# A change to a kernel

A Trainium2 kernel in Tile for eight cores. Each change is traced through the code before it is run; then its result is given, and at the end why.

## The inputs

From the reference program:

~~~python
kernel_name = 'mk_hybrid_d1_jaxref_r4_a27b57'
~~~

The reference program's inputs, by name, type and shape, before any split over the cores:

~~~text
L0_attn_a_x: bfloat16 [8, 512, 256]
L0_attn_a_Wq: bfloat16 [256, 256]
L0_attn_a_Wkv: bfloat16 [256, 256]
L0_attn_a_Wo: bfloat16 [256, 256]
L0_attn_a_bo: bfloat16 [256]
L0_attn_a_Wo0: bfloat16 [256, 256]
L0_attn_a_bo0: bfloat16 [256]
L0_attn_b_Wr: bfloat16 [256, 256]
L0_attn_b_Wk: bfloat16 [256, 256]
L0_attn_b_Wv: bfloat16 [256, 256]
L0_attn_b_Wg: bfloat16 [256, 256]
L0_attn_b_Wt: bfloat16 [256, 256]
L0_attn_b_Wa: bfloat16 [256, 256]
L0_attn_b_Wb: bfloat16 [256, 256]
L0_attn_b_Wo: bfloat16 [256, 256]
L0_attn_b_conv_w: bfloat16 [256, 1, 4]
L0_attn_b_base_decay: bfloat16 [256]
L0_attn_b_ln_weight: bfloat16 [256]
L0_ffn_w_up: bfloat16 [1024, 256]
L0_ffn_w_down: bfloat16 [256, 1024]
~~~

## The kernel

This version passes the check below. Parts that the changes do not touch are left out, as marked.

~~~python
import numpy as np
import ml_dtypes
import concourse.bass as bass
from concourse import mybir
from concourse.kernels.custom_comms.mesh import tile_mesh_allgather_device
A = mybir.AluOpType
F = mybir.ActivationFunctionType
X = mybir.AxisListType.X
f32 = mybir.dt.float32
# ... lines 10 to 16 stand in the diff
    a = ap.unsqueeze(axis)
    shape = list(a.shape)
    shape[axis] = n
    return a.to_broadcast(shape)
def _consts():
    p = np.arange(128)
    same = (p[:, None] // 16 == p[None, :] // 16).astype(np.float32)
    ident = np.eye(128, dtype=np.float32)
    ext = np.zeros((128, 16, 128), np.float32)
    for i in range(16):
        ext[:, i, :] = same * (p[None, :] % 16 == i)
# ... lines 28 to 41 left out
    first = b16(np.concatenate([ident, irep, masks.reshape(128, -1)], 1))
    late = b16(np.concatenate([-same, same / 16, ident * ehi, ident * (eps - ehi), np.ones((128, 128)), ext.reshape(128, -1)], 1))
    rot = np.concatenate([np.cos(fr), np.sin(fr), hm], 1).astype(np.float32)
    return first, late, rot
def kernel(tc, ins, outs):
    nc = tc.nc
    W = {k.replace("L0_", ""): v[:] for k, v in ins.items()}
    out = outs[0]
    first_np, late_np, rot_np = _consts()
    first_d = nc.inline_tensor(first_np, name="c_first")
# ... lines 52 to 57 stand in the diff
        early = ExitStack()
        ep = early.enter_context(tc.sbuf_pool(name="ep", bufs=1))
        xr = ep.tile([128, 4, 256], bf, name="xr")
        nc.sync.dma_start(out=xr[:], in_=W["attn_a_x"][0].rearrange("(a p) d -> p a d", p=128))
        wq = ep.tile([128, 2, 2, 256], bf, name="wq")
        nc.sync.dma_start(out=wq[:, 1], in_=W["attn_a_Wkv"].rearrange("(a p) d -> p a d", p=128))
        nc.sync.dma_start(out=wq[:, 0], in_=W["attn_a_Wq"].rearrange("(a p) d -> p a d", p=128))
        cf = cp.tile([128, first_np.shape[1]], bf, name="cf")
        nc.sync.dma_start(out=cf[:], in_=first_d[:, :])
        rot = ep.tile([128, rot_np.shape[1]], f32, name="rot")
        nc.sync.dma_start(out=rot[:], in_=rot_d[:, :])
        cl = cp.tile([128, late_np.shape[1]], bf, name="cl")
        tu = ep.tile([128, 2, 1024], bf, name="tu")
        td = ep.tile([128, 8, 256], bf, name="td")
        wbT = cp.tile([128, 8, 2, 256], bf, name="wbT")
# ... lines 73 to 75 left out
        for j, nm in enumerate(("Wb", "Wa", "Wv", "Wk", "Wt", "Wr", "Wg", "Wo")):
            nc.sync.dma_start_transpose(out=wbT[:, j], in_=W["attn_b_" + nm])
        wo = ep.tile([128, 2, 2, 256], bf, name="wo")
        for j, nm in enumerate(("attn_a_Wo0", "attn_a_Wo")):
# ... lines 80 to 89 left out
        lnw = cp.tile([128, 256], bf, name="lnw")
        nc.gpsimd.dma_start(out=lnw[:], in_=W["attn_b_ln_weight"].unsqueeze(0).to_broadcast([128, 256]))
        ident = cf[:, 0:128]
        irep = cf[0:64, 128:256]
        masks = cf[0:64, 256:1280].rearrange("p (m k) -> p m k", m=2)
        nblk, blk16, eI, eI2, ones = (cl[:, k * 128:(k + 1) * 128] for k in range(5))
        ext = cl[:, 640:640 + 2048].rearrange("p (i m) -> p i m", i=16)
# ... lines 97 to 101 left out
        def transposes(ps_pool, dst, srcs, eng):
# ... lines 103 to 106 left out
            src = pt[:, 0:n * 128]
            if len(dst.shape) == 3:
                src = src.rearrange("p (a b) -> p a b", a=dst.shape[1])
            if eng == "v":
                nc.vector.tensor_copy(out=dst, in_=src)
            else:
                nc.scalar.copy(out=dst, in_=src)
        def stats(xin):
            mv = sm.tile([128, 4, 2], f32, name="mv")
            st = sm.tile([128, 4, 6], f32, name="st")
            for t in range(4):
                nc.vector.bn_stats(out=st[:, t], in_=xin[:, t])
                nc.vector.bn_aggr(out=mv[:, t], in_=st[:, t])
            return mv
        def normalize(pool, xin, mv, r, nm):
            xn = pool.tile([128, 4, 256], bf, name=nm)
            for t in range(4):
                nc.vector.tensor_scalar(out=xn[:, t], in0=xin[:, t], scalar1=mv[:, t, 0:1], scalar2=r[:, t:t + 1], op0=A.subtract, op1=A.mult)
            return xn
        def to_T(pool, ps_pool, xn, nm):
            xT = pool.tile([128, 2, 512], bf, name=nm)
            for a in range(2):
                transposes(ps_pool, xT[:, a], [xn[:, t, a * 128:(a + 1) * 128] for t in range(4)], "v" if a else "s")
            return xT
# ... lines 131 to 136 stand in the diff
            ap = es.enter_context(tc.sbuf_pool(name="ap", bufs=1))
            aw = es.enter_context(tc.sbuf_pool(name="aw", bufs=3))
            ps = es.enter_context(tc.psum_pool(name="ps", bufs=2))
            pss = es.enter_context(tc.psum_pool(name="pss", bufs=4))
            pso = es.enter_context(tc.psum_pool(name="pso", bufs=2))
            mv = stats(xr)
            r = sm.tile([128, 4], f32, name="lnr")
            nc.scalar.activation(out=r[:], in_=mv[:, :, 1], func=F.Sqrt, bias=EPS5)
            nc.vector.reciprocal(out=r[:], in_=r[:])
            xn = normalize(ap, xr, mv, r, "xna")
            xT = to_T(ap, ps, xn, "xTa")
# ... lines 148 to 150 left out
            nc.vector.tensor_scalar(out=rv[:, :, 0], in0=wv[:, :, 1], scalar1=-1.0, scalar2=None, op0=A.mult)
            nc.vector.tensor_copy(out=rv[:, :, 1], in_=wv[:, :, 0])
            qk = []
            for m in (1, 0):
                dst = ap.tile([128, 2, 512], bf, name=f"qk{m}")
                for g in range(2):
                    tt = []
                    for wsrc, tab in ((wq, cos), (wrot, sin)):
                        p_ = pss.tile([128, 512], f32, name="s_ps")
                        for a in range(2):
                            nc.tensor.matmul(p_[:], wsrc[:, m, a, g * 128:(g + 1) * 128], xT[:, a], start=(a == 0), stop=(a == 1))
                        t_ = aw.tile([128, 512], f32, name="rt")
# ... lines 163 to 168 left out
            for g in range(2):
                for h in range(8):
                    src = qT[:, g].rearrange("p (s q) -> p s q", s=8)
# ... lines 172 to 177 left out
            for nm, src, dst_ in (("u", tu, wuT), ("d", td, wdT)):
                fl, dst = src[:].rearrange("p a b -> p (a b)"), dst_[:].rearrange("p a b -> p (a b)")
                ac = ap.tile([128, 1], f32, name="ac" + nm)
                nc.scalar.activation(out=dst, in_=fl, func=F.Abs, accum_out=ac[:])
                p_ = pss.tile([128, 512], f32, name="s_ps")
# ... lines 183 to 220 left out
                    P = aw.tile([128, 4, 128], bf, name="P")
# ... lines 222 to 243 left out
        def ffn(xin, xout, tag):
            with ExitStack() as es:
                fp = es.enter_context(tc.sbuf_pool(name="fp" + tag, bufs=1))
                fw = es.enter_context(tc.sbuf_pool(name="fw" + tag, bufs=3))
                ps = es.enter_context(tc.psum_pool(name="fps" + tag, bufs=2))
                pso = es.enter_context(tc.psum_pool(name="fpo" + tag, bufs=1))
                mv = stats(xin)
                l = sm.tile([128, 4], f32, name="lnl")
                nc.scalar.activation(out=l[:], in_=mv[:, :, 1], func=F.Sqrt)
                vr = sm.tile([128, 4], f32, name="vr")
                nc.scalar.activation(out=vr[:], in_=mv[:, :, 1], func=F.Sqrt, bias=EPS5)
                r = sm.tile([128, 4], f32, name="ffr")
                nc.vector.scalar_tensor_tensor(out=r[:], in0=vr[:], scalar=1e-8, in1=l[:], op0=A.mult, op1=A.add)
                nc.vector.reciprocal(out=r[:], in_=r[:])
                xn = normalize(fp, xin, mv, r, "xnf")
                xT = to_T(fp, ps, xn, "xTf")
                hT = fp.tile([128, 8, 512], bf, name="hT")
                ssq = pso.tile([128, 4], f32, name="ssq")
                for f in range(8):
                    p_ = ps.tile([128, 512], f32, name="pp")
                    for a in range(2):
                        nc.tensor.matmul(p_[:], wuT[:, a, f * 128:(f + 1) * 128], xT[:, a], start=(a == 0), stop=(a == 1))
                    nc.scalar.activation(out=hT[:, f], in_=p_[:], func=F.Gelu)
                    h2 = fw.tile([128, 512], bf, name="h2")
                    nc.vector.tensor_tensor(out=h2[:], in0=hT[:, f], in1=hT[:, f], op=A.mult)
                    for t in range(4):
                        nc.tensor.matmul(ssq[:, t:t + 1], h2[:, t * 128:(t + 1) * 128], ones[:, 0:1], start=(f == 0 and t == 0), stop=(f == 7 and t == 3), skip_group_check=True)
                sc = sm.tile([128, 4], f32, name="fsc")
                nc.scalar.activation(out=sc[:], in_=ssq[:], func=F.Sqrt, scale=1.0 / 1024)
                nc.vector.tensor_scalar(out=sc[:], in0=sc[:], scalar1=1e-8, scalar2=None, op0=A.add)
                nc.vector.reciprocal(out=sc[:], in_=sc[:])
                for t in range(4):
                    p_ = ps.tile([128, 512], f32, name="pp")
                    for f in range(8):
                        nc.tensor.matmul(p_[:, 0:256], hT[:, f, t * 128:(t + 1) * 128], wdT[:, f], start=(f == 0), stop=(f == 7))
                    nc.vector.scalar_tensor_tensor(out=xout[:, t], in0=p_[:, 0:256], scalar=sc[:, t:t + 1], in1=xin[:, t], op0=A.mult, op1=A.add)
        ffn(x1, x2, "1")
        early.close()
        L, WU, S = 58, 48, 8
        T = L + WU
        CHUNKS = (0, 10, 22, 34, 46, 58)
        NFILL = 1
        C = 2 * S
        with ExitStack() as es:
            bp = es.enter_context(tc.sbuf_pool(name="bp", bufs=1))
            KK = bp.tile([128, L, 9, 2], bf, name="KK")
            BB = bp.tile([128, L, 9, 2], bf, name="BB")
            rT = bp.tile([128, 2, 512], bf, name="rT")
            gT = bp.tile([128, 2, 512], bf, name="gT")
            kL = bp.tile([128, L, 9, 2], bf, name="kL")
            vL = bp.tile([128, L, 9, 2], bf, name="vL")
            wL = bp.tile([128, L, 9, 2], bf, name="wL")
            KV = bp.tile([128, 16, L, 18], bf, name="KV")
            WR = bp.tile([128, 16, L, 18], bf, name="WR")
            xg = bp.tile([128, 4, 256], f32, name="xg")
            kd = nc.dram_tensor("kd", [2, 128, L, 18], bf)
            for t_ in (kL, vL, wL):
                nc.gpsimd.memset(t_[:, WU:L, 8, :], 0.0)
            with ExitStack() as e2:
                pp = e2.enter_context(tc.sbuf_pool(name="pp", bufs=1))
                pw = e2.enter_context(tc.sbuf_pool(name="pw", bufs=2))
                ps = e2.enter_context(tc.psum_pool(name="bps", bufs=2))
                mv = stats(x2)
                r = sm.tile([128, 4], f32, name="bR")
                nc.scalar.activation(out=r[:], in_=mv[:, :, 1], func=F.Sqrt, bias=EPS5)
                nc.vector.reciprocal(out=r[:], in_=r[:])
                xn = normalize(pp, x2, mv, r, "xnb")
                xT = pp.tile([128, 2, 515], bf, name="xTb")
                nc.vector.memset(xT[:, :, 0:3], 0.0)
                for a in range(2):
                    transposes(ps, xT[:, a, 3:515], [xn[:, t, a * 128:(a + 1) * 128] for t in range(4)], "v" if a else "s")
                def proj(j, g):
                    p_ = ps.tile([128, 512], f32, name="pp")
                    for a in range(2):
                        nc.tensor.matmul(p_[:], wbT[:, j, a, g * 128:(g + 1) * 128], xT[:, a, 3:515], start=(a == 0), stop=(a == 1))
                    return p_
                def perm(ap_, dst, g):
                    nt = 8 * L
                    yield ap_[:, 0:nt].rearrange("p (s l) -> p l s", l=L), dst[:, :, 0:8, g], lambda o: o[:, 0:nt].rearrange("p (s l) -> p l s", l=L)
                    yield ap_[:, nt:512], dst[:, 0:512 - nt, 8, g], lambda o: o[:, nt:512]
                ebd = pp.tile([128, 2], f32, name="ebd")
                nc.scalar.activation(out=ebd[:], in_=bd[:], func=F.Exp, scale=-1.0)
                for g in range(2):
                    p_ = proj(4, g)
# ... lines 328 to 334 left out
                    p_ = proj(3, g)
                    for src, dst, _ in perm(p_[:], kL, g):
                        nc.scalar.copy(out=dst, in_=src)
                    p_ = proj(2, g)
# ... lines 339 to 342 left out
                for lo, hi in zip(CHUNKS, CHUNKS[1:]):
                    for k, t_ in enumerate((KV, WR)):
                        for h in range(8):
                            src = bcast(kd[k, h * 16:(h + 1) * 16, lo:hi].rearrange("i l c -> i (l c)"), 16, 0)
                            (nc.sync if h % 2 else nc.sync).dma_start(out=t_[h * 16:(h + 1) * 16, :, lo:hi].rearrange("p i l c -> p i (l c)"), in_=src)
                for g in range(2):
                    p_ = proj(0, g)
# ... lines 350 to 354 left out
                    for src, dst, v_ in perm(p2[:], BB, g):
                        nc.vector.tensor_tensor(out=dst, in0=src, in1=v_(kf[:]), op=A.mult)
                    for j, dst in ((5, rT), (6, gT)):
                        p_ = proj(j, g)
                        th = pw.tile([128, 512], f32, name="th")
                        nc.scalar.activation(out=th[:], in_=p_[:], func=F.Tanh, scale=0.5)
                        nc.gpsimd.tensor_scalar(out=dst[:, g], in0=th[:], scalar1=0.5, scalar2=0.5, op0=A.mult, op1=A.add)
                dg = pp.tile([128, 2, 4, 128], bf, name="dg")
                cs = pp.tile([128, 2, 4], f32, name="cs")
                nc.vector.tensor_scalar(out=cs[:], in0=cw[:], scalar1=0.1, scalar2=None, op0=A.mult)
                for a in range(2):
                    for k in range(4):
                        nc.gpsimd.tensor_scalar(out=dg[:, a, k], in0=ident, scalar1=cs[:, a, k:k + 1], scalar2=None, op0=A.mult)
                for t in range(4):
                    p_ = ps.tile([128, 512], f32, name="pp")
                    for a in range(2):
                        for k in range(4):
                            nc.tensor.matmul(p_[:, a * 128:(a + 1) * 128], xT[:, a, t * 128 + k:t * 128 + k + 128], dg[:, a, k], start=(k == 0), stop=(k == 3))
# ... lines 373 to 621 stand in the diff
            (nc.sync, nc.scalar)[b % 2].dma_start(out=out[b].rearrange("(a p) d -> p a d", p=128), in_=every[:, b].rearrange("p (a d) -> p a d", a=4))
~~~

## The check

Each version is built for the chip and then run in the instruction-level simulator with its race detector on. The run must end, and the outputs must be finite and agree with the reference within bounds. A version can fail by a data race, a semaphore race, a deadlock, NaN or inf, wrong values, a read of memory that it has not written, or a refusal by the build. The simulator fills memory that was never written with NaN and refuses most reads of bytes that still belong to an earlier tile. Tile gives a tile its slot at its first write; tiles of one tag take their slots in the order in which the code first writes them, while other ready work may be reordered; a deadlock over slots is found when the kernel is built.

## Change 1, to the kernel above

~~~diff
--- before.py
+++ after.py
@@ -10,7 +10,8 @@
 bf = mybir.dt.bfloat16
 u16 = mybir.dt.uint16
 NEG = -1.0e30
-HTOL2, HMAX = 0.25e10, 573.0
+HTOL, HMAX = 0.5e5, 573.0
+GROUPS = (0, 16, 30, 42, 50, 54)
 def input_shard_spec():
     return {"L0_attn_a_x": (("core_a", "core_b", "hbm"), None, None)}
 def bcast(ap, n, axis):
@@ -52,6 +53,7 @@
     late_d = nc.inline_tensor(late_np, name="c_late")
     rot_d = nc.inline_tensor(rot_np, name="c_rot")
     from contextlib import ExitStack
+    from types import SimpleNamespace
     with ExitStack() as top:
         cp = top.enter_context(tc.sbuf_pool(name="cp", bufs=1))
         sm = top.enter_context(tc.sbuf_pool(name="sm", bufs=2))
@@ -131,6 +133,7 @@
         x1 = ep.tile([128, 4, 256], f32, name="x1")
         x2 = cp.tile([128, 4, 256], f32, name="x2")
         x3 = cp.tile([128, 4, 256], f32, name="x3")
+        mine = cp.tile([128, 4, 256], bf, name="mine")
         wuT = cp.tile([128, 2, 1024], bf, name="wuT")
         wdT = cp.tile([128, 8, 256], bf, name="wdT")
         with ExitStack() as es:
@@ -373,249 +376,271 @@
                     nc.vector.tensor_tensor(out=xg[:, t], in0=p_[:, 0:256], in1=xn[:, t], op=A.add)
                     nc.gpsimd.tensor_tensor(out=xg[:, t], in0=xg[:, t], in1=x2[:, t], op=A.add)
             oT = bp.tile([128, 2, 512], bf, name="oTb")
+            keep = bp.tile([128, 6, 16, C], bf, name="keep")
+            env = SimpleNamespace()
+            E_ = mybir.EngineType
+            ENGINES = {E_.PE, E_.DVE, E_.Activation, E_.Pool}
+            def scan_pools(es_, tag, first):
+                env.hp = es_.enter_context(tc.sbuf_pool(name="hp" + tag, bufs=1))
+                env.hr = es_.enter_context(tc.sbuf_pool(name="hr" + tag, bufs=2))
+                env.sw = es_.enter_context(tc.sbuf_pool(name="sw" + tag, bufs=3))
+                pp_ = es_.enter_context(tc.psum_pool(name="sp" + tag, bufs=1))
+                if first:
+                    env.H0 = env.hp.tile([128, 2, WU, 16, 8], bf, name="H0")
+                env.warm = pp_.tile([128, 512], f32, name="warm")
+                env.Pt = [pp_.tile([128, 16, 8], f32, name=f"P{x}") for x in range(2)]
+                env.Ut = [pp_.tile([128, 16, 8], f32, name=f"U{x}") for x in range(2)]
+                env.Qt = [pp_.tile([128, 2, 16, 8], f32, name=f"Q{x}") for x in range(2)]
+                env.xt = pp_.tile([128, 2, 256], f32, name="xt")
+            def kv_unit(ch, i, n=1):
+                lo, hi = CHUNKS[ch:ch + 2]
+                v = KV[:, i:i + n, lo:hi].rearrange("p i l c -> p i (l c)")
+                nc.vector.tensor_tensor(out=v, in0=v, in1=bcast(vL[:, lo:hi].rearrange("p l s g -> p (l s g)"), n, 1), op=A.mult)
+            def col(tile_, x, tau):
+                q, l = divmod(tau, L)
+                return tile_[:, :, l, 2 * q + 8 * x:2 * q + 8 * x + 8]
+            def colb(tile_, x, tau):
+                q, l = divmod(tau, L)
+                return bcast(tile_[:, l].rearrange("p s g -> p (s g)")[:, 2 * q + 8 * x:2 * q + 8 * x + 8], 16, 1)
+            def extract(Hu, Hd, n, parts):
+                for k, H in enumerate((Hu, Hd)):
+                    for i in range(16):
+                        yield "pe"
+                        rhs = H(i)
+                        o_ = env.xt[:, k, 0:n]
+                        if len(rhs.shape) == 4:
+                            o_ = o_.rearrange("p (a l c) -> p a l c", a=2, c=8)
+                        else:
+                            o_ = o_.rearrange("p (l c) -> p l c", c=2)
+                        nc.tensor.matmul(o_, ext[:, i], rhs, start=(i == 0), stop=(i == 15), skip_group_check=True)
+                rd = env.hp.tile([128, 256], f32, name="rd")
+                for k in range(0, n, 28):
+                    yield "dve"
+                    nc.vector.reciprocal(out=rd[:, k:min(n, k + 28)], in_=env.xt[:, 1, k:min(n, k + 28)])
+                yield "dve"
+                of = env.hp.tile([128, 256], f32, name="of")
+                nc.vector.scalar_tensor_tensor(out=of[:, 0:n], in0=env.xt[:, 0, 0:n], scalar=16e-5, in1=rd[:, 0:n], op0=A.mult, op1=A.mult)
+                for src, dst, rr in parts(of[:, 0:n]):
+                    yield "dve"
+                    nc.vector.tensor_tensor(out=dst, in0=src, in1=rr, op=A.mult)
+            def parts0(of):
+                for g in range(2):
+                    yield of.rearrange("p (l g) -> p g l", g=2)[:, g], oT[:, g, 0:WU], rT[:, g, 0:WU]
+            def parts1(k, n):
+                def f(of):
+                    for g in range(2):
+                        v = lambda t_: t_[:, g, WU:512].rearrange("p (a s l) -> p a s l", a=2, l=L)[:, :, :, k:k + n]
+                        o = of.rearrange("p (a l s g) -> p g a s l", a=2, s=4, g=2)[:, g]
+                        yield o, v(oT), v(rT)
+                return f
+            class Side:
+                def __init__(self):
+                    self.q, self.kind = [], None
+                def add(self, gen):
+                    self.q.append(gen)
+                    if len(self.q) == 1:
+                        self.kind = next(gen)
+                def go(self, kind, n=1):
+                    k = 0
+                    while self.q and k < n and (kind is None or self.kind == kind):
+                        try:
+                            self.kind = next(self.q[0])
+                        except StopIteration:
+                            self.q.pop(0)
+                            self.kind = next(self.q[0]) if self.q else None
+                        k += 1
+                    return k
+            class Stream:
+                def __init__(self, x, u, ed):
+                    self.x, self.u, self.ed = x, u, ed
+                    self.dprev = None
+                def t(self, nm, dt=bf):
+                    return env.sw.tile([128, 16, 8], dt, name=f"{nm}{self.x}")[:]
+            def run(t0, t1, ust, edst, first):
+                side, hist = Side(), {}
+                todo = [(ch, i) for ch in range(1, 5) for i in range(16)] if first else []
+                st = [Stream(x, ust[x], edst[x]) for x in range(2)]
+                def ring(k, x, tau):
+                    g = max(k_ for k_ in range(len(GROUPS)) if GROUPS[k_] <= tau - WU)
+                    if g not in hist:
+                        hist[g] = (env.hr.tile([128, 2, 16, 16, 8], bf, name="HU"), env.hr.tile([128, 2, 16, 16, 8], bf, name="HD"))
+                    return hist[g][k][:, x, tau - WU - GROUPS[g]]
+                def place(k, s_, tau, nm):
+                    if tau >= WU:
+                        return ring(k, s_.x, tau)
+                    if first and s_.x == 0:
+                        return env.H0[:, k, tau]
+                    return s_.t(nm)
+                def rescale(tau):
+                    return tau % 4 == 3 and tau - 1 > t0
+                def kv_at(s_, tau):
+                    return s_.kv if rescale(tau) else col(KV, s_.x, tau)
+                def half(X, tau, Y, ytau):
+                    go = X is not None and tau < t1
+                    fin = Y is not None and ytau < t1
+                    if X is not None:
+                        sq = X.t("sq")
+                        fresh = tau > t0
+                        if fresh:
+                            X.u = place(0, X, tau, "u")
+                        nc.scalar.activation(out=sq, in_=env.Ut[X.x][:] if fresh else X.u, func=F.Square)
+                        if fresh:
+                            nc.scalar.copy(out=X.u, in_=env.Ut[X.x][:])
+                        if rescale(tau):
+                            edr = X.t("edr")
+                            nc.vector.tensor_tensor(out=edr, in0=X.ed, in1=X.rho, op=A.mult)
+                            X.ed = edr
+                    if Y is not None:
+                        Dp = env.Qt[Y.x][:, 1]
+                        nc.tensor.matmul(Dp, ident, Y.ed, start=True, stop=False, skip_group_check=True)
+                        nc.tensor.matmul(Dp, ident, Y.sr, start=False, stop=True, skip_group_check=True)
+                        edo = place(1, Y, ytau, "ed")
+                        nc.scalar.activation(out=edo, in_=Dp, func=F.Copy, scale=1e-5)
+                        Y.ed = edo
+                    if X is not None:
+                        Q = env.Qt[X.x][:, 0]
+                        nc.tensor.matmul(Q, blk16, sq, start=True, stop=True, skip_group_check=True)
+                        X.sr = X.t("sr")
+                        nc.scalar.activation(out=X.sr, in_=Q, func=F.Sqrt)
+                    if fin:
+                        dk = Y.t("dk")
+                        nc.vector.tensor_tensor(out=dk, in0=Y.sr, in1=kv_at(Y, ytau + 1), op=A.mult)
+                        pb = Y.t("pb")
+                        nc.vector.tensor_tensor(out=pb, in0=env.Pt[Y.x][:], in1=Y.bb if rescale(ytau + 1) else colb(BB, Y.x, ytau + 1), op=A.mult)
+                        U = env.Ut[Y.x]
+                        nc.tensor.matmul(U[:], ident, Y.z, start=True, stop=False)
+                        nc.tensor.matmul(U[:], ident, Y.ws, start=False, stop=False)
+                        nc.tensor.matmul(U[:], ident, dk, start=False, stop=False)
+                        nc.tensor.matmul(U[:], ident, pb, start=False, stop=True)
+                    if go:
+                        m = X.t("m")
+                        nc.vector.tensor_tensor(out=m, in0=X.u, in1=colb(KK, X.x, tau + 1), op=A.mult)
+                        nc.tensor.matmul(env.Pt[X.x][:], nblk, m, start=True, stop=True)
+                    if go and rescale(tau + 2):
+                        rt = X.t("rho", u16)
+                        nc.vector.tensor_scalar(out=rt, in0=X.ed.bitcast(u16), scalar1=-1.0, scalar2=30376.0, op0=A.mult, op1=A.add)
+                        X.rho, X.wr, X.kv = rt.bitcast(bf), X.t("wr"), X.t("kv")
+                        nc.vector.tensor_tensor(out=X.wr, in0=X.rho, in1=col(WR, X.x, tau + 2), op=A.mult)
+                        nc.vector.tensor_tensor(out=X.kv, in0=X.rho, in1=col(KV, X.x, tau + 2), op=A.mult)
+                        busy = True
+                    else:
+                        busy = False
+                    if go and rescale(tau + 1):
+                        X.bb = X.t("bb")
+                        nc.vector.tensor_tensor(out=X.bb, in0=X.rho, in1=colb(BB, X.x, tau + 1), op=A.mult)
+                    if todo and tau >= CHUNKS[todo[0][0] - 1] and tau >= 1 and not busy:
+                        kv_unit(*todo.pop(0))
+                    elif not busy:
+                        side.go("dve")
+                    if go:
+                        X.ws, X.z = X.t("ws"), X.t("z")
+                        nc.gpsimd.tensor_tensor(out=X.ws, in0=X.u, in1=X.wr if rescale(tau + 1) else col(WR, X.x, tau + 1), op=A.mult)
+                        nc.gpsimd.tensor_tensor(out=X.z, in0=X.ed, in1=kv_at(X, tau + 1), op=A.mult)
+                    k = side.go("pe", 4)
+                    if X is not None:
+                        for _ in range(NFILL - k):
+                            nc.tensor.matmul(env.warm[:, 0:128], blk16, sq, start=True, stop=True)
+                    if X is not None and (tau == t1 or (first and tau == WU - 1)):
+                        o = 0 if tau < t1 else 3
+                        for j, t_ in enumerate((X.u, X.ed)):
+                            nc.gpsimd.tensor_copy(out=keep[:, o + j, :, 8 * X.x:8 * X.x + 8], in_=t_)
+                    if Y is not None:
+                        if (first and ytau == WU - 1) or ytau == t1:
+                            nc.gpsimd.tensor_copy(out=keep[:, 2 if ytau < t1 else 5, :, 8 * Y.x:8 * Y.x + 8], in_=edo)
+                    if Y is not None and Y.x == 1:
+                        if first and ytau == WU - 1:
+                            side.add(extract(lambda i: env.H0[:, 0, :, i, 0:2], lambda i: env.H0[:, 1, :, i, 0:2], 2 * WU, parts0))
+                        for k, (lo, hi) in enumerate(zip(GROUPS, GROUPS[1:] + (L,))):
+                            if ytau - WU == hi - 1:
+                                hu, hd = hist[k]
+                                n = hi - lo
+                                side.add(extract(lambda i, hu=hu, n=n: hu[:, :, 0:n, i, :], lambda i, hd=hd, n=n: hd[:, :, 0:n, i, :], 16 * n, parts1(lo, n)))
+                for tau in range(t0, t1 + 1):
+                    half(st[0], tau, st[1] if tau > t0 else None, tau - 1)
+                    half(st[1], tau, st[0], tau)
+                half(None, t1, st[1], t1)
+                side.go(None, 1000)
+            def handoff_flag(tag, ps_, eng):
+                ck = bp.tile([128, 3, 16, C - 2], f32, name="ck")
+                lo, hi = keep[:, :, :, 0:C - 2], keep[:, :, :, 2:C]
+                tt = lambda o, a, b, op: eng.tensor_tensor(out=ck[:, o], in0=a, in1=b, op=op)
+                tt(0, hi[:, 0], lo[:, 5], A.mult)
+                tt(1, lo[:, 3], hi[:, 2], A.mult)
+                tt(2, hi[:, 2], lo[:, 5], A.mult)
+                tt(0, ck[:, 0], ck[:, 1], A.subtract)
+                eng.tensor_scalar(out=ck[:, 2], in0=ck[:, 2], scalar1=HTOL, scalar2=None, op0=A.mult)
+                tt(2, ck[:, 2], ck[:, 2], A.mult)
+                tt(1, ck[:, 0], ck[:, 0], A.mult)
+                nc.vector.tensor_tensor(out=ck[:, 1], in0=ck[:, 1], in1=ck[:, 2], op=A.is_gt)
+                fl = bp.tile([128, 2], f32, name="fl")
+                nc.vector.tensor_reduce(out=fl[:, 0:1], in_=ck[:, 1].rearrange("p i c -> p (i c)"), op=A.add, axis=X)
+                nc.vector.tensor_reduce(out=ck[:, 0, :, 0:2], in_=ck[:, 1].rearrange("p i (s g) -> p i g s", g=2), op=A.add, axis=X)
+                nc.vector.tensor_reduce(out=fl[:, 1:2], in_=ck[:, 0, :, 0:2], op=A.max, axis=mybir.AxisListType.XY)
+                nc.vector.tensor_scalar(out=fl[:, 1:2], in0=fl[:, 1:2], scalar1=2.5, scalar2=1e5, op0=A.is_gt, op1=A.mult)
+                fb = bp.tile([128, 1], bf, name="fb")
+                nc.vector.tensor_tensor(out=fb[:], in0=fl[:, 0:1], in1=fl[:, 1:2], op=A.add)
+                p_ = ps_.tile([128, 1], f32, name="fp" + tag)
+                nc.tensor.matmul(p_[:], ones, fb[:], start=True, stop=True)
+                fi = bp.tile([1, 1], mybir.dt.int32, name="fi" + tag)
+                nc.vector.tensor_scalar(out=fi[:], in0=p_[0:1, 0:1], scalar1=HMAX, scalar2=None, op0=A.is_gt)
+                return fi
+            def load_flag(fi):
+                return nc.values_load(fi[0:1, 0:1], min_val=0, max_val=1)
+            def redo():
+                fu = env.hp.tile([128, 2, 2, 16, 8], bf, name="fu")
+                for k in range(2):
+                    nc.vector.tensor_copy(out=keep[:, k, :, 2:C], in_=keep[:, 3 + k, :, 0:C - 2])
+                    for x in range(2):
+                        nc.vector.tensor_copy(out=fu[:, k, x], in_=keep[:, k, :, 8 * x:8 * x + 8])
+                nc.vector.tensor_copy(out=keep[:, 2, :, 2:C], in_=keep[:, 5, :, 0:C - 2])
+                with tc.manual_schedule(engines=ENGINES):
+                    run(WU - 1, T - 1, (fu[:, 0, 0], fu[:, 0, 1]), (fu[:, 1, 0], fu[:, 1, 1]), False)
+            def output(tag):
+                with ExitStack() as e2:
+                    pw = e2.enter_context(tc.sbuf_pool(name="ow" + tag, bufs=2))
+                    ps = e2.enter_context(tc.psum_pool(name="ops" + tag, bufs=2))
+                    og = pw.tile([128, 2, 512], bf, name="og")
+                    nc.vector.tensor_tensor(out=og[:], in0=oT[:], in1=gT[:], op=A.mult)
+                    for t in range(4):
+                        p_ = ps.tile([128, 512], f32, name="pp")
+                        for g in range(2):
+                            nc.tensor.matmul(p_[:, 0:256], og[:, g, t * 128:(t + 1) * 128], wbT[:, 7, g], start=(g == 0), stop=(g == 1))
+                        jk = pw.tile([128, 256], f32, name="jk")
+                        ss = pw.tile([128, 1], f32, name="ss")
+                        nc.scalar.activation(out=jk[:], in_=p_[:, 0:256], func=F.Square, accum_out=ss[:])
+                        nc.scalar.activation(out=ss[:], in_=ss[:], func=F.Sqrt, scale=1.0 / 256)
+                        nc.vector.tensor_scalar(out=ss[:], in0=ss[:], scalar1=1e-6, scalar2=None, op0=A.add)
+                        nc.vector.reciprocal(out=ss[:], in_=ss[:])
+                        y = pw.tile([128, 256], f32, name="y")
+                        nc.vector.scalar_tensor_tensor(out=y[:], in0=p_[:, 0:256], scalar=ss[:], in1=lnw[:], op0=A.mult, op1=A.mult)
+                        nc.vector.tensor_tensor(out=x3[:, t], in0=y[:], in1=xg[:, t], op=A.add)
+                ffn(x3, mine, tag)
             with ExitStack() as e2:
-                hp_ = e2.enter_context(tc.sbuf_pool(name="hp", bufs=1))
-                hr = e2.enter_context(tc.sbuf_pool(name="hr", bufs=2))
-                sw = e2.enter_context(tc.sbuf_pool(name="sw", bufs=3))
-                ps1 = e2.enter_context(tc.psum_pool(name="sp1", bufs=1))
-                H0 = hp_.tile([128, 2, WU, 16, 8], bf, name="H0")
-                keep = hp_.tile([128, 6, 16, C], bf, name="keep")
-                warm = ps1.tile([128, 512], f32, name="warm")
-                Pt = [ps1.tile([128, 16, 8], f32, name=f"P{x}") for x in range(2)]
-                Ut = [ps1.tile([128, 16, 8], f32, name=f"U{x}") for x in range(2)]
-                Qt = [ps1.tile([128, 2, 16, 8], f32, name=f"Q{x}") for x in range(2)]
-                xt = ps1.tile([128, 2, 256], f32, name="xt")
-                def kv_unit(ch, i, n=1):
-                    lo, hi = CHUNKS[ch:ch + 2]
-                    v = KV[:, i:i + n, lo:hi].rearrange("p i l c -> p i (l c)")
-                    nc.vector.tensor_tensor(out=v, in0=v, in1=bcast(vL[:, lo:hi].rearrange("p l s g -> p (l s g)"), n, 1), op=A.mult)
-                def col(tile_, x, tau):
-                    q, l = divmod(tau, L)
-                    return tile_[:, :, l, 2 * q + 8 * x:2 * q + 8 * x + 8]
-                def colb(tile_, x, tau):
-                    q, l = divmod(tau, L)
-                    return bcast(tile_[:, l].rearrange("p s g -> p (s g)")[:, 2 * q + 8 * x:2 * q + 8 * x + 8], 16, 1)
-                def extract(Hu, Hd, n, parts):
-                    for k, H in enumerate((Hu, Hd)):
-                        for i in range(16):
-                            yield "pe"
-                            rhs = H(i)
-                            o_ = xt[:, k, 0:n]
-                            if len(rhs.shape) == 4:
-                                o_ = o_.rearrange("p (a l c) -> p a l c", a=2, c=8)
-                            else:
-                                o_ = o_.rearrange("p (l c) -> p l c", c=2)
-                            nc.tensor.matmul(o_, ext[:, i], rhs, start=(i == 0), stop=(i == 15), skip_group_check=True)
-                    rd = hp_.tile([128, 256], f32, name="rd")
-                    for k in range(0, n, 22):
-                        yield "dve"
-                        nc.vector.reciprocal(out=rd[:, k:min(n, k + 22)], in_=xt[:, 1, k:min(n, k + 22)])
-                    yield "dve"
-                    of = hp_.tile([128, 256], f32, name="of")
-                    nc.vector.scalar_tensor_tensor(out=of[:, 0:n], in0=xt[:, 0, 0:n], scalar=16e-5, in1=rd[:, 0:n], op0=A.mult, op1=A.mult)
-                    for src, dst, rr in parts(of[:, 0:n]):
-                        yield "dve"
-                        nc.vector.tensor_tensor(out=dst, in0=src, in1=rr, op=A.mult)
-                def parts0(of):
-                    for g in range(2):
-                        yield of.rearrange("p (l g) -> p g l", g=2)[:, g], oT[:, g, 0:WU], rT[:, g, 0:WU]
-                def parts1(k, n):
-                    def f(of):
-                        for g in range(2):
-                            v = lambda t_: t_[:, g, WU:512].rearrange("p (a s l) -> p a s l", a=2, l=L)[:, :, :, k * 16:k * 16 + n]
-                            o = of.rearrange("p (a l s g) -> p g a s l", a=2, s=4, g=2)[:, g]
-                            for a in range(2):
-                                yield o[:, a], v(oT)[:, a], v(rT)[:, a]
-                    return f
-                class Side:
-                    def __init__(self):
-                        self.q, self.kind = [], None
-                    def add(self, gen):
-                        self.q.append(gen)
-                        if len(self.q) == 1:
-                            self.kind = next(gen)
-                    def go(self, kind, n=1):
-                        k = 0
-                        while self.q and k < n and (kind is None or self.kind == kind):
-                            try:
-                                self.kind = next(self.q[0])
-                            except StopIteration:
-                                self.q.pop(0)
-                                self.kind = next(self.q[0]) if self.q else None
-                            k += 1
-                        return k
-                class Stream:
-                    def __init__(self, x, u, ed):
-                        self.x, self.u, self.ed = x, u, ed
-                        self.dprev = None
-                    def t(self, nm, dt=bf):
-                        return sw.tile([128, 16, 8], dt, name=f"{nm}{self.x}")[:]
-                def run(t0, t1, ust, edst, first):
-                    side, hist = Side(), {}
-                    todo = [(ch, i) for ch in range(1, 5) for i in range(16)] if first else []
-                    st = [Stream(x, ust[x], edst[x]) for x in range(2)]
-                    def ring(k, x, tau):
-                        g = (tau - WU) // 16
-                        if g not in hist:
-                            hist[g] = (hr.tile([128, 2, 16, 16, 8], bf, name="HU"), hr.tile([128, 2, 16, 16, 8], bf, name="HD"))
-                        return hist[g][k][:, x, (tau - WU) % 16]
-                    def place(k, s_, tau, nm):
-                        if tau >= WU:
-                            return ring(k, s_.x, tau)
-                        if first and s_.x == 0:
-                            return H0[:, k, tau]
-                        return s_.t(nm)
-                    def rescale(tau):
-                        return tau % 4 == 3 and tau - 1 > t0
-                    def kv_at(s_, tau):
-                        return s_.kv if rescale(tau) else col(KV, s_.x, tau)
-                    def half(X, tau, Y, ytau):
-                        go = X is not None and tau < t1
-                        fin = Y is not None and ytau < t1
-                        if X is not None:
-                            sq = X.t("sq")
-                            fresh = tau > t0
-                            if fresh:
-                                X.u = place(0, X, tau, "u")
-                            nc.scalar.activation(out=sq, in_=Ut[X.x][:] if fresh else X.u, func=F.Square)
-                            if fresh:
-                                nc.scalar.copy(out=X.u, in_=Ut[X.x][:])
-                            if rescale(tau):
-                                edr = X.t("edr")
-                                nc.vector.tensor_tensor(out=edr, in0=X.ed, in1=X.rho, op=A.mult)
-                                X.ed = edr
-                        if Y is not None:
-                            Dp = Qt[Y.x][:, 1]
-                            nc.tensor.matmul(Dp, ident, Y.ed, start=True, stop=False, skip_group_check=True)
-                            nc.tensor.matmul(Dp, ident, Y.sr, start=False, stop=True, skip_group_check=True)
-                            edo = place(1, Y, ytau, "ed")
-                            nc.scalar.activation(out=edo, in_=Dp, func=F.Copy, scale=1e-5)
-                            Y.ed = edo
-                        if X is not None:
-                            Q = Qt[X.x][:, 0]
-                            nc.tensor.matmul(Q, blk16, sq, start=True, stop=True, skip_group_check=True)
-                            X.sr = X.t("sr")
-                            nc.scalar.activation(out=X.sr, in_=Q, func=F.Sqrt)
-                        if fin:
-                            dk = Y.t("dk")
-                            nc.vector.tensor_tensor(out=dk, in0=Y.sr, in1=kv_at(Y, ytau + 1), op=A.mult)
-                            pb = Y.t("pb")
-                            nc.vector.tensor_tensor(out=pb, in0=Pt[Y.x][:], in1=Y.bb if rescale(ytau + 1) else colb(BB, Y.x, ytau + 1), op=A.mult)
-                            U = Ut[Y.x]
-                            nc.tensor.matmul(U[:], ident, Y.z, start=True, stop=False)
-                            nc.tensor.matmul(U[:], ident, Y.ws, start=False, stop=False)
-                            nc.tensor.matmul(U[:], ident, dk, start=False, stop=False)
-                            nc.tensor.matmul(U[:], ident, pb, start=False, stop=True)
-                        if go:
-                            m = X.t("m")
-                            nc.vector.tensor_tensor(out=m, in0=X.u, in1=colb(KK, X.x, tau + 1), op=A.mult)
-                            nc.tensor.matmul(Pt[X.x][:], nblk, m, start=True, stop=True)
-                        if go and rescale(tau + 2):
-                            rt = X.t("rho", u16)
-                            nc.vector.tensor_scalar(out=rt, in0=X.ed.bitcast(u16), scalar1=-1.0, scalar2=30376.0, op0=A.mult, op1=A.add)
-                            X.rho, X.wr, X.kv = rt.bitcast(bf), X.t("wr"), X.t("kv")
-                            nc.vector.tensor_tensor(out=X.wr, in0=X.rho, in1=col(WR, X.x, tau + 2), op=A.mult)
-                            nc.vector.tensor_tensor(out=X.kv, in0=X.rho, in1=col(KV, X.x, tau + 2), op=A.mult)
-                            busy = True
-                        else:
-                            busy = False
-                        if go and rescale(tau + 1):
-                            X.bb = X.t("bb")
-                            nc.vector.tensor_tensor(out=X.bb, in0=X.rho, in1=colb(BB, X.x, tau + 1), op=A.mult)
-                        if todo and tau >= CHUNKS[todo[0][0] - 1] and tau >= 1 and not busy:
-                            kv_unit(*todo.pop(0))
-                        elif not busy:
-                            side.go("dve")
-                        if go:
-                            X.ws, X.z = X.t("ws"), X.t("z")
-                            nc.gpsimd.tensor_tensor(out=X.ws, in0=X.u, in1=X.wr if rescale(tau + 1) else col(WR, X.x, tau + 1), op=A.mult)
-                            nc.gpsimd.tensor_tensor(out=X.z, in0=X.ed, in1=kv_at(X, tau + 1), op=A.mult)
-                        k = side.go("pe", 2)
-                        if X is not None:
-                            for _ in range(NFILL - k):
-                                nc.tensor.matmul(warm[:, 0:128], blk16, sq, start=True, stop=True)
-                        if X is not None and (tau == t1 or (first and tau == WU - 1)):
-                            o = 0 if tau < t1 else 3
-                            for j, t_ in enumerate((X.u, X.ed)):
-                                nc.gpsimd.tensor_copy(out=keep[:, o + j, :, 8 * X.x:8 * X.x + 8], in_=t_)
-                        if Y is not None:
-                            if (first and ytau == WU - 1) or ytau == t1:
-                                nc.gpsimd.tensor_copy(out=keep[:, 2 if ytau < t1 else 5, :, 8 * Y.x:8 * Y.x + 8], in_=edo)
-                        if Y is not None and Y.x == 1:
-                            if first and ytau == WU - 1:
-                                side.add(extract(lambda i: H0[:, 0, :, i, 0:2], lambda i: H0[:, 1, :, i, 0:2], 2 * WU, parts0))
-                            k, n = divmod(ytau - WU, 16)
-                            if ytau >= WU and (n == 15 or ytau == t1):
-                                hu, hd = hist[k]
-                                side.add(extract(lambda i, hu=hu, n=n: hu[:, :, 0:n + 1, i, :], lambda i, hd=hd, n=n: hd[:, :, 0:n + 1, i, :], 16 * (n + 1), parts1(k, n + 1)))
-                    for tau in range(t0, t1 + 1):
-                        half(st[0], tau, st[1] if tau > t0 else None, tau - 1)
-                        half(st[1], tau, st[0], tau)
-                    half(None, t1, st[1], t1)
-                    side.go(None, 1000)
+                scan_pools(e2, "a", True)
                 kv_unit(0, 0, 16)
-                ed0 = hp_.tile([128, 16, 8], bf, name="ed0")
+                ed0 = env.hp.tile([128, 16, 8], bf, name="ed0")
                 nc.vector.memset(ed0[:], 1e-5)
-                nc.vector.tensor_copy(out=H0[:, 0, 0], in_=col(KV, 0, 0))
-                E_ = mybir.EngineType
-                with tc.manual_schedule(engines={E_.PE, E_.DVE, E_.Activation, E_.Pool}):
-                    run(0, T - 1, (H0[:, 0, 0], col(KV, 1, 0)), (ed0[:], ed0[:]), True)
-                def handoff_flag(k):
-                    ck = hp_.tile([128, 3, 16, C - 2], f32, name="ck")
-                    lo, hi = keep[:, :, :, 0:C - 2], keep[:, :, :, 2:C]
-                    nc.vector.tensor_tensor(out=ck[:, 0], in0=hi[:, 0], in1=lo[:, 5], op=A.mult)
-                    nc.vector.tensor_tensor(out=ck[:, 1], in0=lo[:, 3], in1=hi[:, 2], op=A.mult)
-                    nc.vector.tensor_tensor(out=ck[:, 2], in0=hi[:, 2], in1=lo[:, 5], op=A.mult)
-                    nc.vector.tensor_tensor(out=ck[:, 0], in0=ck[:, 0], in1=ck[:, 1], op=A.subtract)
-                    nc.vector.scalar_tensor_tensor(out=ck[:, 2], in0=ck[:, 2], scalar=HTOL2, in1=ck[:, 2], op0=A.mult, op1=A.mult)
-                    nc.vector.tensor_tensor(out=ck[:, 1], in0=ck[:, 0], in1=ck[:, 0], op=A.mult)
-                    nc.vector.tensor_tensor(out=ck[:, 1], in0=ck[:, 1], in1=ck[:, 2], op=A.is_gt)
-                    fl = sw.tile([128, 2], f32, name="fl")
-                    nc.vector.tensor_reduce(out=fl[:, 0:1], in_=ck[:, 1].rearrange("p i c -> p (i c)"), op=A.add, axis=X)
-                    nc.vector.tensor_reduce(out=ck[:, 0, :, 0:2], in_=ck[:, 1].rearrange("p i (s g) -> p i g s", g=2), op=A.add, axis=X)
-                    nc.vector.tensor_reduce(out=fl[:, 1:2], in_=ck[:, 0, :, 0:2], op=A.max, axis=mybir.AxisListType.XY)
-                    nc.vector.tensor_scalar(out=fl[:, 1:2], in0=fl[:, 1:2], scalar1=2.5, scalar2=1e5, op0=A.is_gt, op1=A.mult)
-                    fb = sw.tile([128, 1], bf, name="fb")
-                    nc.vector.tensor_tensor(out=fb[:], in0=fl[:, 0:1], in1=fl[:, 1:2], op=A.add)
-                    p_ = warm
-                    nc.tensor.matmul(p_[:, 0:1], ones, fb[:], start=True, stop=True)
-                    fi = hp_.tile([1, 1], mybir.dt.int32, name=f"fi{k}")
-                    nc.vector.tensor_scalar(out=fi[:], in0=p_[0:1, 0:1], scalar1=HMAX, scalar2=None, op0=A.is_gt)
-                    return nc.values_load(fi[0:1, 0:1], min_val=0, max_val=1)
-                def redo():
-                    fu = hp_.tile([128, 2, 2, 16, 8], bf, name="fu")
-                    for k in range(2):
-                        nc.vector.tensor_copy(out=keep[:, k, :, 2:C], in_=keep[:, 3 + k, :, 0:C - 2])
-                        for x in range(2):
-                            nc.vector.tensor_copy(out=fu[:, k, x], in_=keep[:, k, :, 8 * x:8 * x + 8])
-                    nc.vector.tensor_copy(out=keep[:, 2, :, 2:C], in_=keep[:, 5, :, 0:C - 2])
-                    with tc.manual_schedule(engines={E_.PE, E_.DVE, E_.Activation, E_.Pool}):
-                        run(WU - 1, T - 1, (fu[:, 0, 0], fu[:, 0, 1]), (fu[:, 1, 0], fu[:, 1, 1]), False)
-                with tc.If(handoff_flag(0) > 0):
+                nc.vector.tensor_copy(out=env.H0[:, 0, 0], in_=col(KV, 0, 0))
+                with tc.manual_schedule(engines=ENGINES):
+                    run(0, T - 1, (env.H0[:, 0, 0], col(KV, 1, 0)), (ed0[:], ed0[:]), True)
+            with ExitStack() as e2:
+                fps = e2.enter_context(tc.psum_pool(name="fga", bufs=1))
+                fi = handoff_flag("a", fps, nc.gpsimd)
+                output("2")
+            with tc.If(load_flag(fi) > 0):
+                with ExitStack() as e2:
+                    scan_pools(e2, "b", False)
                     redo()
-                    with tc.If(handoff_flag(1) > 0):
-                        with tc.For_i(0, S - 2, 1):
+                with ExitStack() as e2:
+                    fps = e2.enter_context(tc.psum_pool(name="fgb", bufs=1))
+                    fi2 = handoff_flag("b", fps, nc.vector)
+                with tc.If(load_flag(fi2) > 0):
+                    with tc.For_i(0, S - 2, 1):
+                        with ExitStack() as e2:
+                            scan_pools(e2, "c", False)
                             redo()
-            with ExitStack() as e2:
-                pw = e2.enter_context(tc.sbuf_pool(name="ow", bufs=2))
-                ps = e2.enter_context(tc.psum_pool(name="ops", bufs=2))
-                nc.vector.tensor_tensor(out=oT[:], in0=oT[:], in1=gT[:], op=A.mult)
-                for t in range(4):
-                    p_ = ps.tile([128, 512], f32, name="pp")
-                    for g in range(2):
-                        nc.tensor.matmul(p_[:, 0:256], oT[:, g, t * 128:(t + 1) * 128], wbT[:, 7, g], start=(g == 0), stop=(g == 1))
-                    jk = pw.tile([128, 256], f32, name="jk")
-                    ss = pw.tile([128, 1], f32, name="ss")
-                    nc.scalar.activation(out=jk[:], in_=p_[:, 0:256], func=F.Square, accum_out=ss[:])
-                    nc.scalar.activation(out=ss[:], in_=ss[:], func=F.Sqrt, scale=1.0 / 256)
-                    nc.vector.tensor_scalar(out=ss[:], in0=ss[:], scalar1=1e-6, scalar2=None, op0=A.add)
-                    nc.vector.reciprocal(out=ss[:], in_=ss[:])
-                    y = pw.tile([128, 256], f32, name="y")
-                    nc.vector.scalar_tensor_tensor(out=y[:], in0=p_[:, 0:256], scalar=ss[:], in1=lnw[:], op0=A.mult, op1=A.mult)
-                    nc.vector.tensor_tensor(out=x3[:, t], in0=y[:], in1=xg[:, t], op=A.add)
+                output("3")
         lp = top.enter_context(tc.sbuf_pool(name="lp", bufs=1))
-        mine = lp.tile([128, 4, 256], bf, name="mine")
-        ffn(x3, mine, "2")
         every = lp.tile([128, 8, 1024], bf, name="every")
         tile_mesh_allgather_device(tc, every[:], mine[:].rearrange("p a b -> p (a b)"), "R p f -> S p R f", replica_groups=[list(range(8))])
         for b in range(8):
~~~

### Trace

1. Hunks in order.
 - Constants: `HTOL2` becomes `HTOL = 0.5e5`, and `GROUPS = (0, 16, 30, 42, 50, 54)` is new.
 - `SimpleNamespace` is imported.
 - `mine` (2048 B) moves from `lp` to `cp`.
 - The scan hunk moves `keep`, `ck`, `fl`, `fb` and `fi` to `bp`, and `scan_pools` builds the pools for tags a, b and c.
 - `extract` takes reciprocals in pieces of 28, and `parts1` yields 2 parts rather than 4.
 - `ring` uses six uneven groups on tags `HU`/`HD` (`bufs=2`), and `side.go("pe", 4)` replaces 2.
 - The flag arithmetic moves to `nc.gpsimd`, with a PSUM tile `fp`+tag.
 - `output` runs once before the flag branch and again inside it.

2. Is the threshold the same? (0.5e5)² = 0.25e10. The code scales `ck[:, 2]` by HTOL and squares it, and squares `ck[:, 0]`, so the comparison is the same. The GpSimd operands are `keep` and `ck`, both SBUF. The PSUM tile is written by a matmul and read by `nc.vector.tensor_scalar`. All of these are legal.

3. PSUM banks. `scan_pools` has warm, P0, P1, U0, U1, Q0, Q1 and xt (2*256*4 = 2048 B), which is 8. The pools are closed before `fga` opens. After that there is 1 for the flag and 2 for `ops`, and later the ffn pools. This fits.

4. SBUF in scan a, in bytes.
 - Printed `cp` tiles: wbT 8192, cf 2560, cl 5376, x2+x3 8192, lnw 512, wuT+wdT 8192, mine 2048 = 35072. `sm` is about 640.
 - `bp`: five L tiles 5*2112 (2088 padded to a multiple of 32) = 10560, rT+gT 4096, KV+WR 66816, xg 4096, oT 2048, keep 3072, ck 2688, four small tiles 128 = 93504.
 - Scan: H0 24576, HU/HD 4*8192 = 32768, rd+of 2048, ed0 256, and `sw` with 26 tags*768 = 19968, giving 79616.
 - Total 208832 of about 212800, unseen small tiles aside. The old code held, by the same count, fu 1024, an `ed0` tag in `sw` 768, fl/fb 192 and two flags 64, and no `mine`: 208704. Growth is 128 B, so the space most likely holds.

5. Does `ring` index in bounds? tau - 48 runs 0..57. The groups start at tau 48, 64, 78, 90, 98 and 102, with sizes 16, 14, 12, 8, 4 and 4, so each index is at most 15. `extract` reads 0:n of exactly the written columns.

6. Do the readers of a ring tile come before the tile that takes its slot? With `bufs=2`, group g+2 takes group g's slot at its first write. The old code had groups of 16 only. Side work needs counting by hand. Each half gives one "dve" action if not `busy` (`rescale(tau + 2)` means tau % 4 == 1) and up to four "pe" actions after it. One extraction is 32 PE actions (HU 16, then HD 16), then ceil(16·size/28) reciprocals, one scalar_tensor_tensor and 2 parts. Write (x, tau) for a half.

7. Is DVE side work blocked by `todo`? There are 64 units. Chunk 4 becomes eligible at tau 34: 34-36 take 6, 38-40 take 12, 42-43 take 16. `todo` is empty after tau 43, so it does not disturb the extractions.

8. First trips. H0 is added at the end of (0,48). Its PE actions take 8 halves, (1,48) to (0,52). Its DVE actions, 4+1+2 = 7, end at (1,56). Group 0 is added at (0,64), PE to (0,68), DVE 10+1+2 = 13 to (1,76). Group 2 first writes at tau 78, so that slot is free.

9. Middle. Group 1 is added at (0,78), PE to (0,82), DVE 8+1+2 = 11: (1,82), 83, 84, 86, 87, 88, ending at (1,88). Group 3 starts at tau 90, which is fine. Group 2 is added at (0,90) to an empty queue, PE (1,90) to (0,94). Group 4 starts at tau 98, also fine. Group 2's DVE actions are 7+1+2 = 10: (1,94) 1, tau 95 3, tau 96 5, tau 97 busy, tau 98 7, tau 99 9, (0,100) 10.

10. Last. Group 3 (tau 90..97) is added at the end of (0,98), behind group 2. `go` primes it only on the pop, at (0,100). The same half's `side.go("pe", 4)` then runs 4 actions. Counts: (0,100) 4, (1,100) 8, (0,101) 12, (1,101) 16. HU of group 3 is fully read just in time for half (0,102), where `nc.scalar.copy(out=X.u, ...)` first writes HU of group 5. Then (0,102) gives 20, (1,102) 24, (0,103) 28, (1,103) 32.

11. When is HD of group 5 first written? `edo = place(1, Y, ytau, "ed")` with Y = st[0], ytau = 102 runs in half (1,102), ahead of that half's `side.go`. By then only 4 of group 3's 16 HD matmuls are in the program. Group 4 holds the other slot (tau 98..101, its extraction not begun). So the activation must wait for 12 matmuls that come later in the code.

12. Can those matmuls still run? The scan is under `tc.manual_schedule(engines=ENGINES)` with PE and Activation included, which is taken here to keep code order. Activation stands at `edo`. The next four extraction matmuls, in half (1,102), might issue. But in half (0,103) the `sq` Square activation sits behind `edo`, and PE's `nc.tensor.matmul(Q, blk16, sq, ...)` needs `sq` and stands ahead of actions 25..28. PE waits for Activation, and Activation waits for PE's last HD reads of group 3. That is a cycle, and the slot can never be released.

13. Was there any slack missed? A "dve" action more in tau 94..100 would have to come from a non-busy half, and all of those are used. At (0,100) a start one half earlier would still leave 24 actions before the HD write of 32 needed. The cycle does not hinge on an off-by-one.

14. The redo runs have t0 = 47, with the same `rescale` phase and the same groups, so from tau 90 on they repeat the problem.

15. Remaining places. `fi` is written before `load_flag`. `og` is separate, so `oT` survives for the second `output`. `mine` is rewritten by `output("3")` inside the If, ordered by Tile. `x3` is likewise rewritten. `extract` uses `env` while its pools are open, because `side.go(None, 1000)` drains it. No fault found there.

16. Weighing: the HD slot cycle at tau 102 is fixed by the code order and found when the kernel is built, before any value exists. The doubt is whether the builder might move PE extraction matmuls forward inside the manual schedule. The forecast is a deadlock over the `HD` slots.

Verdict before the run: it deadlocks (chance of passing: 11 in 100).

### Result

The version deadlocked.

~~~text
concourse.bass_interp.DeadlockException: Deadlock detected!
Tile HD_7252 (needed by I-7287, InstActivation from kernel.py::498) is waiting for a slot of tag 'HD' (without tag= or offset=, a tile's tag is its name) of pool 'hra' (bufs=2); all of that tag's slots are held by HD_6540, HD_7012.
If the tiles on a line above must be live at the same time, raise bufs= for their tag or give some of them another tag.
Core 0, ins I-7290, InstActivation from kernel.py::504 deadlocked waiting for instruction I-7287, InstActivation from kernel.py::498 to start in instruction I-7290
Core 0, ins I-7313, InstActivation from kernel.py::486 deadlocked waiting for instruction I-7290, InstActivation from kernel.py::504 to start in instruction I-7313
Core 0, ins I-7314, InstTensorCopy from kernel.py::488 deadlocked waiting for instruction I-7313, InstActivation from kernel.py::486 to start in instruction I-7314
Core 0, ins I-7316, InstTensorTensor from kernel.py::491 deadlocked waiting for instruction I-7287, InstActivation from kernel.py::498 to complete in instruction I-7316
Core 0, ins I-7317, InstMatmult from kernel.py::495 deadlocked waiting for instruction I-7290, InstActivation from kernel.py::504 to complete in instruction I-7317
Core 0, ins I-7318, InstMatmult from kernel.py::496 deadlocked waiting for instruction I-7290, InstActivation from kernel.py::504 to complete in instruction I-7318
Core 0, ins I-7318, InstMatmult from kernel.py::496 deadlocked waiting for instruction I-7317, InstMatmult from kernel.py::495 to start in instruction I-7318
Core 0, ins I-7319, InstActivation from kernel.py::498 deadlocked waiting for instruction I-7318, InstMatmult from kernel.py::496 to complete in instruction I-7319
Core 0, ins I-7319, InstActivation from kernel.py::498 deadlocked waiting for instruction I-7314, InstTensorCopy from kernel.py::488 to start in instruction I-7319
Core 0, ins I-7319, InstActivation from kernel.py::498 deadlocked waiting f
~~~

## Trying a fix

Steps 10 to 12 found it: I-7287 is the `edo` activation needing HD_7252, the `HD` tile of group 5. Both `HD` slots of pool `hra` are held by HD_6540 and HD_7012, likely groups 3 and 4. A repair must start no `HD` tile before group 3's reads.

~~~diff
--- before.py
+++ after.py
@@ -12,5 +12,5 @@
 NEG = -1.0e30
 HTOL, HMAX = 0.5e5, 573.0
-GROUPS = (0, 16, 30, 42, 50, 54)
+GROUPS = (0, 16, 30, 42, 50)
 def input_shard_spec():
     return {"L0_attn_a_x": (("core_a", "core_b", "hbm"), None, None)}
~~~

Group 4 now covers tau 98 to 105 and nothing follows it, so group 3's slot is not asked for again. Group 4 needs group 2's slot at tau 98, and group 2's 32 matmuls end at (0,94). Its extraction has 8 times 16 = 128 columns, within `xt`. The redo runs have the same groups. The remaining risk is a hidden fault in the branch with its pools and flags, which the deadlock kept out of sight. Chance of passing: 75 in 100.

The patched version passed the check.

The run confirms that five groups order and agree with the reference; the patched version was not run on a chip. The patch cures the fault, for the redo runs too, which share `GROUPS`. It gives up the sixth group: the last extraction covers 8 steps, not 4. "must start no `HD` tile before group 3's reads" is false: group 4's starts at tau 98, before them, in group 2's released slot.

## Why change 1 failed

The deciding rule is the one on slots under The check, that a tile takes its slot at its first write, together with this: the slot is free only once its earlier tile has had its last use, here its last read. The fixed order put that write ahead of those reads, and put on PE, ahead of the reads still to come, matmuls that wait for Activation, which is held at that write.

Before the change, groups of 16, 16, 16 and 10 left time: group 1's 32 reads ended at (0,91), and its slot was wanted at tau 96.

On a chip. The build stops while the instructions are being ordered, so no program exists and nothing reaches a chip.

The trace in hindsight. The forecast was right, by the right cause. Steps 10 and 11 decided it, and their counts hold when recounted.

Step 6 is false in "groups of 16 only": 58 = 16+16+16+10, so the old last group had 10. Nothing rested on it. Step 13 is false in "all of those are used": half (0,94) is not busy, but the head of the queue is still "pe" when its `side.go("dve")` runs, so it takes no DVE action. Half (1,100) takes none either, since group 3's "pe" is then at the head. The counts in steps 9 and 10 already leave both out. Step 1 is too broad in "The flag arithmetic moves to `nc.gpsimd`": the `is_gt` comparison and the reductions stay on `nc.vector`, and flag "b" passes `nc.vector` for the rest.

Step 12 is right that the `Q` matmul needs `sq`, but PE stops before it: the `Dp` matmuls stand earlier in the same half, and the message shows them waiting for the `X.sr` activation.

Step 12 assumed that the manual schedule keeps code order; the result supports this and settles step 16's doubt. Step 4's space sum rested partly on tiles left out; the patched version keeps the same tile sizes and passes, so the space holds. Step 14's repeat was not seen by itself, since the message names only pool `hra`. The runs do not show whether the inputs took the redo branch.

To carry over. When ring groups, or the side work that reads them, change under a fixed code order, count for each group the half in which its last queued read is issued, backlog of earlier groups included, against the half that first writes the tile taking its slot. A read that comes later in the code than that write closes a cycle only if it, or something ahead of it in its engine's order, waits, directly or through other engines, for the write. Count each tag separately, since here HU just cleared and HD did not.
